# A change to a kernel

A Trainium2 kernel in Tile for eight cores. Each change is traced through the code before it is run; then its result is given, and at the end why.

## The inputs

From the reference program:

~~~python
kernel_name = 'mk_prb_d1_jaxref_r8_b42707'
_drawn_inputs = setup_float32
def setup_float32(seed: int=0):
    np.random.seed(seed)
    _w = jnp.asarray
    def _L0_attn_setup():
        import jax, jax.numpy as jnp
        import numpy as np
        B, T, D, R = (4, 256, 128, 32)
        key = jax.random.key(0)
        kx, ku = jax.random.split(key)
        x = jax.random.normal(kx, (B, T, D), dtype=jnp.float32)
        U = jax.random.normal(ku, (D, R), dtype=jnp.float32) * 0.05
        return {'x': x, 'U': U}
    _L0_attn_in = _L0_attn_setup()
    def _L0_ffn_setup():
        import jax, jax.numpy as jnp
        import numpy as np
        B, S, H = (4, 256, 128)
        E, K = (8, 2)
        I_R, I_S = (4 * H, 8 * H)
        CAP_FACTOR = 1.25
        SCALE = 1.0
        key = jax.random.key(0)
        ks = jax.random.split(key, 9)
        std = 0.02
        return {'x': jax.random.normal(ks[0], (B, S, H), jnp.float32), 'router_w': std * jax.random.normal(ks[1], (E, H), jnp.float32), 'rg': std * jax.random.normal(ks[2], (E, H, I_R), jnp.float32), 'ru': std * jax.random.normal(ks[3], (E, H, I_R), jnp.float32), 'rd': std * jax.random.normal(ks[4], (E, I_R, H), jnp.float32), 'sg': std * jax.random.normal(ks[5], (H, I_S), jnp.float32), 'su': std * jax.random.normal(ks[6], (H, I_S), jnp.float32), 'sd': std * jax.random.normal(ks[7], (I_S, H), jnp.float32)}
    _L0_ffn_in = _L0_ffn_setup()
    _d = {'L0_attn_x': _L0_attn_in['x'], 'L0_attn_U': _L0_attn_in['U'], 'L0_ffn_router_w': _L0_ffn_in['router_w'], 'L0_ffn_rg': _L0_ffn_in['rg'], 'L0_ffn_ru': _L0_ffn_in['ru'], 'L0_ffn_rd': _L0_ffn_in['rd'], 'L0_ffn_sg': _L0_ffn_in['sg'], 'L0_ffn_su': _L0_ffn_in['su'], 'L0_ffn_sd': _L0_ffn_in['sd']}
    _x0 = _d['L0_attn_x']
    _d['L0_attn_x'] = jax.random.normal(jax.random.fold_in(jax.random.key(0), 1), (4, 512, 128), dtype=_x0.dtype)
    del _x0
    return _d
def setup_float32(seed=0):
    import zlib
    import numpy as np
    out = dict(_drawn_inputs(seed))
    spreads = {}
    factors = {'L0_attn_U': 8.0,
     'L0_ffn_router_w': 8.0,
     'L0_ffn_rg': 8.0,
     'L0_ffn_ru': 8.0,
     'L0_ffn_rd': 8.0,
     'L0_ffn_sg': 6.802,
     'L0_ffn_su': 6.762,
     'L0_ffn_sd': 6.765}
    for name, (base, spread) in spreads.items():
        noise = np.random.default_rng([zlib.crc32(name.encode()), seed]).standard_normal(out[name].shape)
        drawn = base * np.exp(spread * noise) if base else spread * noise
        out[name] = jnp.asarray(drawn.astype(out[name].dtype))
    for name, factor in factors.items():
        out[name] = (out[name] * factor).astype(out[name].dtype)
    return out
def setup_inputs():
    return {k: jnp.asarray(v).astype(jnp.bfloat16) for k, v in setup_float32(0).items()}
~~~

## The kernel

This version passes the check below.

~~~python
import concourse.bass as bass
from concourse import mybir
A = mybir.AluOpType
F = mybir.ActivationFunctionType
AX = mybir.AxisListType
BF = mybir.dt.bfloat16
FH = mybir.dt.float16
FP = mybir.dt.float32
ENG = mybir.EngineType
CAP = 320
CHUNKS = [(0, 128), (128, 128), (256, 64)]
BIG = 512.0
OFFMAX = 400.0
LN_EPS = 1e-5
RMS_EPS = 1.1920928955078125e-07
NR = 130
def input_shard_spec():
    return {
        "L0_attn_x": (("core_a", "core_b"), "hbm", None),
        "L0_ffn_rg": (("core_a", "core_b", "hbm"), None, None),
        "L0_ffn_ru": (("core_a", "core_b", "hbm"), None, None),
        "L0_ffn_rd": (("core_a", "core_b", "hbm"), None, None),
    }
def kernel(tc, ins, outs):
    nc = tc.nc
    with (
        tc.sbuf_pool(name="sb", bufs=1) as sb,
        tc.psum_pool(name="ps", bufs=1) as ps,
        tc.manual_schedule(engines={ENG.PE, ENG.Activation, ENG.DVE, ENG.Pool, ENG.SP}),
    ):
        body(tc, nc, sb, ps, ins, outs)
def body(tc, nc, sb, ps, ins, outs):
    V, G, T, SC = nc.vector, nc.gpsimd, nc.tensor, nc.scalar
    x_d = ins["L0_attn_x"][:, :, :].rearrange("a t h -> (a t) h")
    out_d = outs[0][:, :, :].flatten_outer_dims().rearrange("(r p i) h -> p r (i h)", r=8, i=2)
    def S(shape, dtype, name):
        return sb.tile(shape, dtype, name=name)
    def P(shape, dtype, name, tag, bufs):
        return ps.tile(shape, dtype, name=name, tag=tag, bufs=bufs)
    x = S([128, 2, 128], BF, "x")
    nc.sync.dma_start(out=x[:], in_=x_d.rearrange("(i p) h -> p i h", i=2))
    SC.preload_act_table(F.Silu)
    rw = S([8, 128], BF, "rw")
    SC.dma_start(out=rw[:], in_=ins["L0_ffn_router_w"][:, :])
    sg = S([128, 1024], BF, "sg")
    nc.sync.dma_start(out=sg[:], in_=ins["L0_ffn_sg"][:, :])
    su = S([128, 1024], BF, "su")
    nc.sync.dma_start(out=su[:], in_=ins["L0_ffn_su"][:, :])
    u = S([128, 128], BF, "u")
    nc.sync.dma_start(out=u[:, 0:32], in_=ins["L0_attn_U"][:, :])
    rga = S([128, 512], BF, "rga")
    rgb = S([128, 512], BF, "rgb")
    rua = S([128, 512], BF, "rua")
    rub = S([128, 512], BF, "rub")
    for ta, tb, name in ((rga, rgb, "L0_ffn_rg"), (rua, rub, "L0_ffn_ru")):
        src = ins[name][:, :, :].rearrange("e h i -> h (e i)")
        nc.sync.dma_start(out=ta[1:128, :], in_=src[0:127, :])
        nc.sync.dma_start(out=ta[0:1, :], in_=src[127:128, :])
        nc.sync.dma_start(out=tb[:], in_=src[127:128, :].to_broadcast([128, 512]))
    rd = S([128, 4, 128], BF, "rd")
    sd = S([128, 8, 128], BF, "sd")
    xr = S([128, 2, 128], BF, "xr")
    ones_b = S([128, 128], BF, "ones_b")
    V.memset(ones_b[:], 1.0)
    wz = S([128, 512], BF, "wz")
    V.memset(wz[:], 0.0)
    pid_v = V.partition_id()
    ident = S([128, 128], BF, "ident")
    G.affine_select(out=ident[:], in_=ones_b[:], pattern=[[-1, 128]], compare_op=A.is_equal,
                    fill=0.0, base=0, channel_multiplier=1)
    tri_i = S([128, 128], BF, "tri_i")
    G.affine_select(out=tri_i[:], in_=ones_b[:], pattern=[[1, 128]], compare_op=A.is_ge,
                    fill=0.0, base=0, channel_multiplier=-1)
    nhalf = S([128, 4], FP, "nhalf")
    G.memset(nhalf[:], -0.5)
    iota_c = S([128, 128, 8], BF, "iota_c")
    G.iota(iota_c[:], [[1, 128], [0, 8]], base=1, channel_multiplier=0,
           allow_small_or_imprecise_dtypes=True)
    cidx = S([128, 3], FP, "cidx")
    G.iota(cidx[:], [[128, 3]], base=int(BIG) + 1, channel_multiplier=1,
           allow_small_or_imprecise_dtypes=True)
    identh = S([128, 128], FH, "identh")
    G.tensor_copy(identh[:], ident[:])
    rmask = S([128, 32], FP, "rmask")
    V.memset(rmask[:, 0:16], 1.0)
    V.memset(rmask[:, 16:32], 0.0)
    zero16 = S([128, 16], FP, "zero16")
    V.memset(zero16[:], 0.0)
    offs = S([128, 17], FP, "offs")
    V.memset(offs[:, 0:1], 0.0)
    nones = S([32, 128], FP, "nones")
    V.memset(nones[:], 0.0)
    for c in (32, 64, 96):
        V.memset(nones[:, c:c + 1], -0.5)
    kq = S([128, 256], BF, "kq")
    qt = S([97, 256], BF, "qt")
    pwarm = P([128, 512], FP, "pwarm", "b", 1)
    def warm(n, cols=128):
        for _ in range(n):
            T.matmul(pwarm[:, 0:cols], lhsT=ones_b[:], rhs=wz[:, 0:cols], start=True, stop=True)
    msg = S([128, 32], BF, "msg")
    msg_all = S([128, 8, 32], BF, "msg_all")
    xw = S([128, 2 * NR + 16], BF, "xw")
    xw_all = S([128, 8, 2 * NR + 16], BF, "xw_all")
    xn = xw[:, 0:2 * NR].rearrange("p (i f) -> p i f", i=2)
    xn_all = xw_all[:, :, 0:2 * NR].rearrange("p r (i f) -> p r i f", i=2)
    kq_all = S([128, 8, 256], BF, "kq_all")
    eo = [S([n, 128], BF, f"eo{k}") for k, (_, n) in enumerate(CHUNKS)]
    eo_all = [S([n, 8, 128], BF, f"eo_all{k}") for k, (_, n) in enumerate(CHUNKS)]
    fin = S([128, 256], BF, "fin")
    fin_all = S([128, 8, 256], BF, "fin_all")
    V.memset(xn[:, :, 0:1], 0.0)
    V.memset(xn[:, :, 129:130], 1.0)
    V.memset(u[:, 32:128], 0.0)
    V.memset(qt[0:64, :], 0.0)
    V.memset(qt[64:97, :], 1.0)
    pid_t = T.partition_id()
    warm(2, 384)
    warm(1, 256)
    shared = [msg_all[:], xw_all[:], kq_all[:]] + [t[:] for t in eo_all] + [fin_all[:]]
    with tc.collective(replica_groups=[list(range(8))], shared_outs=shared, sems=8) as cc:
        s_msg, s_xa, s_xb, s_kq, s_e0, s_e1, s_e2, s_fin = cc.sems
        s_e = [s_e0, s_e1, s_e2]
        pid_g = G.partition_id()
        def bcast(dst, src, sem):
            n = cc.remote_dma_broadcast_einops(dst, src, remote_sem=sem, repeat="R p f -> S p R f")
            cc.wait_inc(sem, n, acquire=[dst])
        pxt = P([128, 2, 128], BF, "pxt", "sm", 2)
        for i in range(2):
            T.transpose(pxt[:, i], x[:, i], ident[:])
        prw = P([128, 8], BF, "prw", "sm", 2)
        T.transpose(prw[:], rw[:], ident[0:8, 0:8])
        xt = S([128, 2, 128], BF, "xt")
        rwt = S([128, 8], BF, "rwt")
        SC.copy(xt[:], pxt[:])
        SC.copy(rwt[:], prw[:])
        warm(5)
        st = S([128, 2, 6], FP, "st")
        mv = S([128, 2, 2], FP, "mv")
        for i in range(2):
            V.bn_stats(st[:, i], x[:, i])
        for i in range(2):
            V.bn_aggr(mv[:, i], st[:, i])
        pv = S([128, 4], FP, "pv")
        V.tensor_scalar(pv[:, 0:2], mv[:, :, 1], LN_EPS, None, A.add)
        V.tensor_scalar(pv[:, 2:4], mv[:, :, 1], 1.0 + RMS_EPS, RMS_EPS * LN_EPS, A.mult, A.add)
        rs = S([128, 4], FP, "rs")
        G.tensor_tensor(rs[:], pv[:], nhalf[:], A.pow)
        pws = P([128, 8], FP, "pws", "sm", 2)
        T.matmul(pws[:], lhsT=ones_b[:], rhs=rwt[:], start=True, stop=True)
        pl = P([128, 2, 8], FP, "pl", "a", 1)
        for i in range(2):
            T.matmul(pl[:, i], lhsT=xt[:, i], rhs=rwt[:], start=True, stop=True)
        warm(9)
        corr = S([128, 2, 8], FP, "corr")
        V.tensor_tensor(corr[:], pws[:].unsqueeze(1).to_broadcast([128, 2, 8]),
                        mv[:, :, 0:1].to_broadcast([128, 2, 8]), A.mult)
        lg = S([128, 2, 8], FP, "lg")
        m8 = S([128, 2, 8], FP, "m8")
        V.tensor_tensor(lg[:], pl[:], corr[:], A.subtract)
        for i in range(2):
            V.max(m8[:, i], lg[:, i])
        sel = S([128, 2, 8], BF, "sel")
        V.tensor_tensor(sel[:], lg[:], m8[:, :, 1:2].to_broadcast([128, 2, 8]), A.is_ge)
        pp = P([128, 2, 8], FP, "pp", "sm", 2)
        T.matmul(pp[:], lhsT=tri_i[:], rhs=sel[:], start=True, stop=True)
        pc = P([128, 16], FP, "pc", "a", 1)
        T.matmul(pc[:], lhsT=ones_b[:], rhs=sel[:].rearrange("p i e -> p (i e)"), start=True, stop=True)
        warm(2)
        sm = S([128, 2], FP, "sm")
        zb = S([128, 2], FP, "zb")
        V.tensor_tensor(sm[:], m8[:, :, 0], m8[:, :, 1], A.add)
        V.scalar_tensor_tensor(zb[:], sm[:], -0.5, rs[:, 2:4], A.mult, A.mult)
        th = S([128, 2, 8], FP, "th")
        for i in range(2):
            SC.activation(th[:, i], lg[:, i], F.Tanh, scale=rs[:, 2 + i:3 + i], bias=zb[:, i:i + 1])
        V.tensor_tensor(msg[:, 0:16].rearrange("p (i e) -> p i e", i=2), pp[:], sel[:], A.mult)
        V.tensor_copy(msg[:, 16:32], pc[:])
        bcast(msg_all[:], msg[:], s_msg)
        V.tensor_scalar(xn[:, 0, 1:129], x[:, 0], mv[:, 0, 0:1], rs[:, 0:1], A.subtract, A.mult)
        bcast(xw_all[:, :, 0:NR], xw[:, 0:NR], s_xa)
        V.tensor_scalar(xn[:, 1, 1:129], x[:, 1], mv[:, 1, 0:1], rs[:, 1:2], A.subtract, A.mult)
        V.tensor_scalar(xw[:, 2 * NR:], th[:].rearrange("p i e -> p (i e)"), 0.5, 0.5, A.mult, A.add)
        bcast(xw_all[:, :, NR:], xw[:, NR:], s_xb)
        qbig = S([128, 2, 8], FP, "qbig")
        V.scalar_tensor_tensor(qbig[:], pp[:], BIG, sel[:], A.add, A.mult)
        pxn = P([128, 2, 128], BF, "pxn", "sm", 2)
        for i in range(2):
            T.transpose(pxn[:, i], xn[:, i, 1:129], ident[:])
        warm(2)
        xnt = S([128, 256], BF, "xnt")
        SC.copy(xnt[:], pxn[:].rearrange("p i t -> p (i t)"))
        hs = S([128, 8, 256], BF, "hs")
        sgs = S([128, 8, 256], BF, "sgs")
        pus, pgs = [], []
        def shared_mm(c, tags=(("gu", 4), ("gu", 4))):
            pg = P([128, 2, 256], FP, f"pg{c}", *tags[0])
            pu = P([128, 2, 256], FP, f"pu{c}", *tags[1])
            pgs.append(pg)
            pus.append(pu)
            for j in range(2):
                T.matmul(pg[:, j], lhsT=sg[:, 2 * c + j::8], rhs=xnt[:], start=True, stop=True)
            for j in range(2):
                T.matmul(pu[:, j], lhsT=su[:, 2 * c + j::8], rhs=xnt[:], start=True, stop=True)
        def shared_silu(c):
            SC.activation(sgs[:, 2 * c:2 * c + 2], pgs[c][:], F.Silu)
            if c < 2:
                sus = S([128, 2, 256], BF, f"sus{c}")
                SC.copy(sus[:], pus[c][:])
                pus[c] = sus
        def shared_mult(c, eng):
            eng.tensor_tensor(hs[:, 2 * c:2 * c + 2], sgs[:, 2 * c:2 * c + 2], pus[c][:], A.mult)
        py = P([128, 256], FP, "py", "sm", 2)
        T.matmul(py[:], lhsT=u[:], rhs=xnt[:], start=True, stop=True)
        shared_mm(0)
        SC.copy(kq[0:32], py[0:32])
        shared_silu(0)
        shared_mm(1)
        qc = S([128, 2, 8, 2], BF, "qc")
        for j in (1, 0):
            V.tensor_copy(qc[:, j], msg_all[:].rearrange("p r (k i e) -> p k r i e", k=2, i=2)[:, j, :, :, bass.ds(pid_v, 1)]
                          .rearrange("p r i o -> p r (i o)"))
        V.tensor_tensor_scan(offs[:, 1:17], qc[:, 1].rearrange("p r i -> p (r i)"), zero16[:], 0.0, A.add, A.add)
        offi = S([128, 16], mybir.dt.int32, "offi")
        V.tensor_scalar(offi[:], offs[:, 0:16], float(CAP), None, A.min)
        oh = S([128, 128, 16], BF, "oh")
        for h in range(2):
            V.tensor_tensor(oh[:, :, 8 * h:8 * h + 8], iota_c[:],
                            qc[:, 0, 4 * h:4 * h + 4].rearrange("p r i -> p (r i)").unsqueeze(1).to_broadcast([128, 128, 8]),
                            A.is_equal)
        _, first = nc.values_load_multi_w_load_instructions(
            offi[0:1, :], engines=(ENG.PE,), min_val=0, max_val=CAP,
            skip_runtime_bounds_check_because="sums of counts, capped by the min above")
        own = S([128, 8, 16], FP, "own")
        G.tensor_tensor(own[:].rearrange("p e (r i) -> p e r i", i=2),
                        msg_all[:].rearrange("p r (k i e) -> p k e r i", k=2, i=2)[:, 1],
                        rmask[:, bass.ds(16 - 2 * pid_g, 16)].rearrange("p (r i) -> p r i", i=2)
                        .unsqueeze(1).to_broadcast([128, 8, 8, 2]), A.mult)
        ysq = S([32, 256], FP, "ysq")
        G.tensor_tensor(ysq[:], kq[0:32], kq[0:32], A.mult)
        rgd = S([128, 512], BF, "rgd")
        rud = S([128, 512], BF, "rud")
        G.tensor_tensor(rgd[:], rga[:], rgb[:], A.subtract)
        V.tensor_copy(xn_all[:, :, :, 0], xw_all[:, :, 2 * NR:].rearrange("p r (i e) -> p r i e", i=2)
                      [:, :, :, bass.ds(pid_v, 1)].rearrange("p r i o -> p r (i o)"))
        offo = S([128, 2, 8], FP, "offo")
        V.tensor_reduce(offo[:, 0], own[:], AX.X, A.add)
        V.tensor_tensor(rud[:], rua[:], rub[:], A.subtract)
        V.tensor_tensor(offo[:, 1], offo[:, 0], msg[:, 16:24], A.add)
        gpos = S([128, 2, 8], FH, "gpos")
        pn = P([128, 256], FP, "pn", "sm", 2)
        T.matmul(pn[:], lhsT=u[:], rhs=xnt[:], start=True, stop=False)
        shared_silu(1)
        SC.dma_start(out=rd[:], in_=ins["L0_ffn_rd"][:, :, :].rearrange("e (p k) h -> p (e k) h", k=4))
        SC.dma_start(out=sd[:], in_=ins["L0_ffn_sd"][:, :].rearrange("(p k) h -> p k h", k=8))
        SC.dma_start(out=xr[:], in_=x_d.rearrange("(p i) h -> p i h", i=2))
        pg2 = P([128, 2, 256], FP, "pg2", "gu", 4)
        for j in range(2):
            T.matmul(pg2[:, j], lhsT=sg[:, 4 + j::8], rhs=xnt[:], start=True, stop=True)
        T.matmul(pn[:], lhsT=nones[:], rhs=ysq[:], start=False, stop=True)
        SC.copy(kq[:], pn[:])
        V.tensor_tensor(kq[96:97, :], pn[96:97, :], kq[96:97, :], A.subtract)
        V.scalar_tensor_tensor(gpos[:], offo[:], OFFMAX, qbig[:], A.min, A.add)
        shared_mult(0, G)
        G.tensor_copy(qt[0:33], kq[0:33])
        G.memset(kq[32:33, :], 1.0)
        bcast(kq_all[0:97], kq[0:97], s_kq)
        shared_mult(1, G)
        SC.activation(sgs[:, 4:6], pg2[:], F.Silu)
        pxg = P([128, 512], FP, "pxg", "sm", 2)
        T.matmul(pxg[:], lhsT=ones_b[:], rhs=wz[:], start=True, stop=False)
        posb = S([128, 8, 2, 128], FH, "posb")
        pbs = {}
        def pos_mm(e2, tag):
            pb = P([128, 2, 2, 128], FP, f"pb{e2}", tag, 1)
            pbs[e2] = pb
            for j in range(2):
                for i in range(2):
                    e = e2 * 2 + j
                    T.matmul(pb[:, j, i], lhsT=gpos[:, i, e:e + 1].to_broadcast([128, 128]), rhs=identh[:], start=True, stop=True)
        def pos_copy(e2):
            SC.copy(posb[:, 2 * e2:2 * e2 + 2], pbs[e2][:])
        for t in range(16):
            T.matmul(pxg[:, bass.ds(first[t], 128)], lhsT=xn_all[:, t // 2, t % 2, 0:128], rhs=oh[:, :, t],
                     start=False, stop=(t == 15))
        pu2 = P([128, 2, 256], FP, "pu2", "gu", 4)
        for j in range(2):
            T.matmul(pu2[:, j], lhsT=su[:, 4 + j::8], rhs=xnt[:], start=True, stop=True)
        pgs.append(pg2)
        pus.append(pu2)
        shared_mm(3, (("a", 1), ("b", 1)))
        xgt = S([128, CAP], BF, "xgt")
        SC.copy(xgt[:, 0:128], pxg[:, 0:128])
        V.tensor_copy(xgt[:, 128:320], pxg[:, 128:320])
        shared_mult(2, V)
        shared_silu(3)
        shared_mult(3, V)
        eg = [S([128, 4, n], BF, f"eg{k}") for k, (_, n) in enumerate(CHUNKS)]
        eh = [S([128, 4, n], BF, f"eh{k}") for k, (_, n) in enumerate(CHUNKS)]
        wv = S([128, 3], FP, "wv")
        pe, peg, peu = [None] * 3, [None] * 3, [None] * 3
        def gate_up(k):
            c0, n = CHUNKS[k]
            peg[k] = P([128, 4, n], FP, f"peg{k}", "gu", 4)
            peu[k] = P([128, 4, n], FP, f"peu{k}", "gu", 4)
            for j in range(4):
                T.matmul(peg[k][:, j], lhsT=rgd[:, j::4], rhs=xgt[:, c0:c0 + n], start=True, stop=True)
            for j in range(4):
                T.matmul(peu[k][:, j], lhsT=rud[:, j::4], rhs=xgt[:, c0:c0 + n], start=True, stop=True)
        def silu_mult(k):
            SC.activation(eg[k][:], peg[k][:], F.Silu)
            V.tensor_tensor(eh[k][:], eg[k][:], peu[k][:], A.mult)
        def weights():
            pw = P([128, 3], FP, "pw", "sm", 2)
            for k, (c0, n) in enumerate(CHUNKS):
                T.matmul(pw[0:n, k:k + 1], lhsT=xgt[:, c0:c0 + n], rhs=ident[:, 0:1], start=True, stop=True)
            V.tensor_copy(wv[:, 0:2], pw[:, 0:2])
            V.tensor_copy(wv[0:64, 2:3], pw[0:64, 2:3])
        def down(k):
            n = CHUNKS[k][1]
            pe[k] = P([n, 128], FP, f"pe{k}", "sm", 2)
            for j in range(4):
                T.matmul(pe[k][:], lhsT=eh[k][:, j], rhs=rd[:, j], start=(j == 0), stop=(j == 3))
        def send(k):
            n = CHUNKS[k][1]
            V.tensor_scalar(eo[k][:], pe[k][:], wv[0:n, k:k + 1], None, A.mult)
            bcast(eo_all[k][:], eo[k][:], s_e[k])
        gk = [S([n, 8, 256], BF, f"g{k}") for k, (_, n) in enumerate(CHUNKS)]
        def combine_onehot(k, h):
            n = CHUNKS[k][1]
            a, b = 4 * h, 4 * h + 4
            V.tensor_scalar(gk[k][:, a:b].rearrange("p e t -> p (e t)"), posb[0:n, a:b].rearrange("p e i t -> p (e i t)"),
                            cidx[0:n, k:k + 1], None, A.is_equal)
        gate_up(0)
        weights()
        gate_up(1)
        silu_mult(0)
        pos_mm(0, "a")
        silu_mult(1)
        pos_copy(0)
        down(0)
        send(0)
        pos_mm(1, "b")
        gate_up(2)
        silu_mult(2)
        pos_copy(1)
        pos_mm(2, "a")
        down(1)
        send(1)
        pos_copy(2)
        pos_mm(3, "b")
        down(2)
        send(2)
        pos_copy(3)
        kb = (pid_t // 2) * 2
        pr = S([128, 4, 256], BF, "pr")
        for c in range(2):
            psc = P([128, 2, 256], FP, f"psc{c}", "gu", 4)
            for j in range(2):
                T.matmul(psc[:, j], lhsT=kq_all[0:97, bass.ds(kb + c, 1), j * 128:(j + 1) * 128].rearrange("p r t -> p (r t)"),
                         rhs=qt[:], start=True, stop=True)
            SC.activation(pr[:, 2 * c:2 * c + 2], psc[:], F.Exp, scale=2.0)
        for k, h in ((0, 0), (1, 0), (0, 1), (1, 1), (2, 0), (2, 1)):
            combine_onehot(k, h)
        po = [P([128, 128], FP, "po0", "a", 1), P([128, 128], FP, "po1", "b", 1)]
        for i in range(2):
            for k in range(8):
                T.matmul(po[i][:], lhsT=hs[:, k, i::2], rhs=sd[:, k], start=(k == 0), stop=False)
        def combine(k):
            for i in range(2):
                for e in range(8):
                    T.matmul(po[i][:], lhsT=gk[k][:, e, i::2], rhs=eo_all[k][:, e], start=False, stop=(k == 2 and e == 7))
        combine(0)
        base = S([128, 2, 128], FP, "base")
        rinv = S([128, 2], FP, "rinv")
        for i in range(2):
            pav = P([128, 129], FP, f"pav{i}", "sm", 2)
            for j in range(4):
                T.matmul(pav[:], lhsT=pr[:, j, i::2],
                         rhs=xn_all[:, bass.ds(kb + j // 2, 1), j % 2, 1:130].rearrange("p r h -> p (r h)"),
                         start=(j == 0), stop=(j == 3))
            V.reciprocal(rinv[:, i:i + 1], pav[:, 128:129])
            V.scalar_tensor_tensor(base[:, i], pav[:, 0:128], rinv[:, i:i + 1], xr[:, i], A.mult, A.add)
        combine(1)
        combine(2)
        for i in range(2):
            V.tensor_tensor(fin[:, i * 128:(i + 1) * 128], base[:, i], po[i][:], A.add)
        bcast(fin_all[:], fin[:], s_fin)
    nc.sync.dma_start(out=out_d, in_=fin_all[:])
~~~

## The check

Each version is built for the chip and then run in the instruction-level simulator with its race detector on. The run must end, and the outputs must be finite and agree with the reference within bounds. A version can fail by a data race, a semaphore race, a deadlock, NaN or inf, wrong values, a read of memory that it has not written, or a refusal by the build. The simulator fills memory that was never written with NaN and refuses most reads of bytes that still belong to an earlier tile. Tile gives a tile its slot at its first write; tiles of one tag take their slots in the order in which the code first writes them, while other ready work may be reordered; a deadlock over slots is found when the kernel is built.

## Change 1, to the kernel above

~~~diff
--- before.py
+++ after.py
@@ -204,7 +204,7 @@
                 T.matmul(pu[:, j], lhsT=su[:, 2 * c + j::8], rhs=xnt[:], start=True, stop=True)
         def shared_silu(c):
             SC.activation(sgs[:, 2 * c:2 * c + 2], pgs[c][:], F.Silu)
-            if c < 2:
+            if c == 0:
                 sus = S([128, 2, 256], BF, f"sus{c}")
                 SC.copy(sus[:], pus[c][:])
                 pus[c] = sus
@@ -231,48 +231,58 @@
         _, first = nc.values_load_multi_w_load_instructions(
             offi[0:1, :], engines=(ENG.PE,), min_val=0, max_val=CAP,
             skip_runtime_bounds_check_because="sums of counts, capped by the min above")
+        pn = P([128, 256], FP, "pn", "sm", 2)
+        T.matmul(pn[:], lhsT=u[:], rhs=xnt[:], start=True, stop=False)
+        ysq = S([32, 256], FP, "ysq")
+        G.tensor_tensor(ysq[:], kq[0:32], kq[0:32], A.mult)
+        pg2 = P([128, 2, 256], FP, "pg2", "gu", 4)
+        pu2 = P([128, 2, 256], FP, "pu2", "gu", 4)
+        pg3 = P([128, 2, 256], FP, "pg3", "a", 1)
+        pu3 = P([128, 2, 256], FP, "pu3", "b", 1)
+        pgs += [pg2, pg3]
+        pus += [pu2, pu3]
+        rest = [(pg3, sg, 6), (pg3, sg, 7), (pu3, su, 6), (pu3, su, 7), (pg2, sg, 4), (pg2, sg, 5), (pu2, su, 4), (pu2, su, 5)]
+        def rest_mm():
+            t, wt, k = rest.pop(0)
+            T.matmul(t[:, k % 2], lhsT=wt[:, k::8], rhs=xnt[:], start=True, stop=True)
+        rest_mm()
+        rest_mm()
+        T.matmul(pn[:], lhsT=nones[:], rhs=ysq[:], start=False, stop=True)
         own = S([128, 8, 16], FP, "own")
         G.tensor_tensor(own[:].rearrange("p e (r i) -> p e r i", i=2),
                         msg_all[:].rearrange("p r (k i e) -> p k e r i", k=2, i=2)[:, 1],
                         rmask[:, bass.ds(16 - 2 * pid_g, 16)].rearrange("p (r i) -> p r i", i=2)
                         .unsqueeze(1).to_broadcast([128, 8, 8, 2]), A.mult)
-        ysq = S([32, 256], FP, "ysq")
-        G.tensor_tensor(ysq[:], kq[0:32], kq[0:32], A.mult)
         rgd = S([128, 512], BF, "rgd")
         rud = S([128, 512], BF, "rud")
         G.tensor_tensor(rgd[:], rga[:], rgb[:], A.subtract)
         V.tensor_copy(xn_all[:, :, :, 0], xw_all[:, :, 2 * NR:].rearrange("p r (i e) -> p r i e", i=2)
                       [:, :, :, bass.ds(pid_v, 1)].rearrange("p r i o -> p r (i o)"))
+        V.tensor_tensor(rud[:], rua[:], rub[:], A.subtract)
         offo = S([128, 2, 8], FP, "offo")
         V.tensor_reduce(offo[:, 0], own[:], AX.X, A.add)
-        V.tensor_tensor(rud[:], rua[:], rub[:], A.subtract)
-        V.tensor_tensor(offo[:, 1], offo[:, 0], msg[:, 16:24], A.add)
         gpos = S([128, 2, 8], FH, "gpos")
-        pn = P([128, 256], FP, "pn", "sm", 2)
-        T.matmul(pn[:], lhsT=u[:], rhs=xnt[:], start=True, stop=False)
         shared_silu(1)
         SC.dma_start(out=rd[:], in_=ins["L0_ffn_rd"][:, :, :].rearrange("e (p k) h -> p (e k) h", k=4))
         SC.dma_start(out=sd[:], in_=ins["L0_ffn_sd"][:, :].rearrange("(p k) h -> p k h", k=8))
         SC.dma_start(out=xr[:], in_=x_d.rearrange("(p i) h -> p i h", i=2))
-        pg2 = P([128, 2, 256], FP, "pg2", "gu", 4)
-        for j in range(2):
-            T.matmul(pg2[:, j], lhsT=sg[:, 4 + j::8], rhs=xnt[:], start=True, stop=True)
-        T.matmul(pn[:], lhsT=nones[:], rhs=ysq[:], start=False, stop=True)
         SC.copy(kq[:], pn[:])
+        shared_mult(1, V)
+        V.tensor_tensor(offo[:, 1], offo[:, 0], msg[:, 16:24], A.add)
         V.tensor_tensor(kq[96:97, :], pn[96:97, :], kq[96:97, :], A.subtract)
         V.scalar_tensor_tensor(gpos[:], offo[:], OFFMAX, qbig[:], A.min, A.add)
-        shared_mult(0, G)
         G.tensor_copy(qt[0:33], kq[0:33])
         G.memset(kq[32:33, :], 1.0)
         bcast(kq_all[0:97], kq[0:97], s_kq)
-        shared_mult(1, G)
-        SC.activation(sgs[:, 4:6], pg2[:], F.Silu)
+        shared_mult(0, G)
+        shared_silu(3)
+        shared_silu(2)
         pxg = P([128, 512], FP, "pxg", "sm", 2)
         T.matmul(pxg[:], lhsT=ones_b[:], rhs=wz[:], start=True, stop=False)
         posb = S([128, 8, 2, 128], FH, "posb")
         pbs = {}
         def pos_mm(e2, tag):
-            pb = P([128, 2, 2, 128], FP, f"pb{e2}", tag, 1)
+            pb = P([128, 2, 2, 128], FP, f"pb{e2}", *tag)
             pbs[e2] = pb
             for j in range(2):
                 for i in range(2):
@@ -283,18 +293,13 @@
         for t in range(16):
             T.matmul(pxg[:, bass.ds(first[t], 128)], lhsT=xn_all[:, t // 2, t % 2, 0:128], rhs=oh[:, :, t],
                      start=False, stop=(t == 15))
-        pu2 = P([128, 2, 256], FP, "pu2", "gu", 4)
-        for j in range(2):
-            T.matmul(pu2[:, j], lhsT=su[:, 4 + j::8], rhs=xnt[:], start=True, stop=True)
-        pgs.append(pg2)
-        pus.append(pu2)
-        shared_mm(3, (("a", 1), ("b", 1)))
+            if t % 2 == 1 and rest:
+                rest_mm()
+        shared_mult(3, V)
         xgt = S([128, CAP], BF, "xgt")
         SC.copy(xgt[:, 0:128], pxg[:, 0:128])
         V.tensor_copy(xgt[:, 128:320], pxg[:, 128:320])
         shared_mult(2, V)
-        shared_silu(3)
-        shared_mult(3, V)
         eg = [S([128, 4, n], BF, f"eg{k}") for k, (_, n) in enumerate(CHUNKS)]
         eh = [S([128, 4, n], BF, f"eh{k}") for k, (_, n) in enumerate(CHUNKS)]
         wv = S([128, 3], FP, "wv")
@@ -331,24 +336,31 @@
             a, b = 4 * h, 4 * h + 4
             V.tensor_scalar(gk[k][:, a:b].rearrange("p e t -> p (e t)"), posb[0:n, a:b].rearrange("p e i t -> p (e i t)"),
                             cidx[0:n, k:k + 1], None, A.is_equal)
+        po = P([128, 2, 128], FP, "po", "a", 1)
+        def shared_down(i):
+            for k in range(8):
+                T.matmul(po[:, i], lhsT=hs[:, k, i::2], rhs=sd[:, k], start=False, stop=False)
+        pos_mm(0, ("b", 1))
         gate_up(0)
         weights()
+        T.matmul(po[:].rearrange("p i h -> p (i h)"), lhsT=ones_b[:], rhs=wz[:, 0:256], start=True, stop=False)
         gate_up(1)
+        pos_copy(0)
         silu_mult(0)
-        pos_mm(0, "a")
+        pos_mm(1, ("b", 1))
+        pos_copy(1)
         silu_mult(1)
-        pos_copy(0)
         down(0)
         send(0)
-        pos_mm(1, "b")
         gate_up(2)
         silu_mult(2)
-        pos_copy(1)
-        pos_mm(2, "a")
+        pos_mm(2, ("b", 1))
+        pos_copy(2)
+        shared_down(0)
         down(1)
         send(1)
-        pos_copy(2)
-        pos_mm(3, "b")
+        pos_mm(3, ("b", 1))
+        shared_down(1)
         down(2)
         send(2)
         pos_copy(3)
@@ -362,14 +374,10 @@
             SC.activation(pr[:, 2 * c:2 * c + 2], psc[:], F.Exp, scale=2.0)
         for k, h in ((0, 0), (1, 0), (0, 1), (1, 1), (2, 0), (2, 1)):
             combine_onehot(k, h)
-        po = [P([128, 128], FP, "po0", "a", 1), P([128, 128], FP, "po1", "b", 1)]
-        for i in range(2):
-            for k in range(8):
-                T.matmul(po[i][:], lhsT=hs[:, k, i::2], rhs=sd[:, k], start=(k == 0), stop=False)
         def combine(k):
             for i in range(2):
                 for e in range(8):
-                    T.matmul(po[i][:], lhsT=gk[k][:, e, i::2], rhs=eo_all[k][:, e], start=False, stop=(k == 2 and e == 7))
+                    T.matmul(po[:, i], lhsT=gk[k][:, e, i::2], rhs=eo_all[k][:, e], start=False, stop=(k == 2 and i == 1 and e == 7))
         combine(0)
         base = S([128, 2, 128], FP, "base")
         rinv = S([128, 2], FP, "rinv")
@@ -384,6 +392,6 @@
         combine(1)
         combine(2)
         for i in range(2):
-            V.tensor_tensor(fin[:, i * 128:(i + 1) * 128], base[:, i], po[i][:], A.add)
+            V.tensor_tensor(fin[:, i * 128:(i + 1) * 128], base[:, i], po[:, i], A.add)
         bcast(fin_all[:], fin[:], s_fin)
     nc.sync.dma_start(out=out_d, in_=fin_all[:])
~~~

### Trace

1. Hunks in order.
 - `shared_silu`: the SBUF copy of `pus[c]` is kept only for c == 0; `pu1` now stays in PSUM (tag "gu").
 - Middle hunk: `pn` moves up. `pg2`, `pu2` ("gu"), `pg3` ("a") and `pu3` ("b") are declared together, and `rest` holds eight matmuls. `ysq` moves before `own`. `shared_mult(1)` goes from G to V, and `shared_mult(0, G)` goes after the kq broadcast. `shared_silu(3)` and `shared_silu(2)` come before `pxg`.
 - The `pxg` loop issues `rest_mm()` on odd t. `shared_mult(3, V)` moves before `xgt`.
 - `pos_mm` takes a (tag, bufs) tuple, and all four `pb` tiles use ("b", 1).
 - `po` becomes one tile [128, 2, 128] in tag "a", zeroed by a `wz` matmul with start=True. `shared_down` and `combine` then accumulate with start=False.

2. PSUM budget. Tags are "b" 1, "sm" 2, "a" 1 and "gu" 4, eight banks in all. `pb` is 2·2·128·4 = 2048 bytes, one bank. `po` is 2·128·4 = 1024 bytes. `pg3` and `pu3` are 2·256·4 = 2048 bytes. No tag gains a slot, so space is unchanged.

3. Can G read `pu1`? `shared_mult(1, V)` runs on VectorE, with one PSUM input (`pu1`) and one SBUF input (`sgs`). The Trainium skill's PSUM page allows at most one PSUM tensor input for VectorE and none for GpSimd. `shared_mult(0, G)` reads `pus[0]`, which `shared_silu(0)` replaced with `sus0` in SBUF. Both are legal.

4. List indices. After `shared_mm(0)` and `shared_mm(1)`, `pgs` = [pg0, pg1]; `+= [pg2, pg3]` makes indices 2 and 3 right. `shared_silu(3)` reads `pgs[3]` = pg3 into `sgs[:, 6:8]`, and `shared_silu(2)` reads pg2 into `sgs[:, 4:6]`. The mults match. In `rest`, `t[:, k % 2]` with k = 6, 7, 4, 5 gives j = 0, 1, 0, 1, and `wt[:, k::8]` equals the old `2 * c + j::8`. The values match.

5. When are the `rest` tiles written? The list is pg3 (6, 7), pu3 (6, 7), pg2 (4, 5), pu2 (4, 5). Two calls precede the second `pn` matmul, so pg3 is complete. The other six run at t = 1, 3, 5, 7, 9, 11: pu3, pu3, pg2, pg2, pu2, pu2. Then `rest` is empty.
 The call `shared_silu(2)` stands in the code before the `pxg` loop and reads pg2, which is written inside that loop, at t = 5 and t = 7. In program order the read of pg2 precedes its first write.

6. Does anything order that read after the writes? Tile traces dependencies as instructions are issued in the Python code: a read takes its RAW edge from earlier recorded writes. At `shared_silu(2)` no write to pg2 has been recorded. `rest_mm()` was called exactly twice before it, at `rest_mm()` / `rest_mm()`, and both popped pg3 entries. A third call between is needed, so the lines between are read again: the `own` block, `rgd`, `xn_all`, `rud`, `offo`, `gpos`, `shared_silu(1)`, the DMAs, `SC.copy(kq[:], pn[:])`, `shared_mult(1, V)`, the kq steps, `bcast`, `shared_mult(0, G)`, `shared_silu(3)`. None calls `rest_mm`.
 So the activation on `pgs[2][:]` names a tile that has never been written. Tile gives a slot at the first write, so at this read pg2 has none. No later line repairs `sgs[:, 4:6]`: `shared_mult(2, V)` reads it after the loop without another silu.

7. What form does the failure take? The read comes before any writer, under `tc.manual_schedule(engines={...Activation...})`, which keeps ScalarE's instructions in code order. If the builder lets it through, the bank holds NaN or an earlier "gu" tile's bytes, and the simulator refuses such a read. If the builder itself rejects a read of a tile with no slot, that is still a read of unwritten memory. A wait on the later matmuls would be needed for right values, and nothing printed makes a read wait for a later write. Could it be a deadlock instead? That would need the read to depend on the matmul, an edge opposite to code order.

8. Remaining places, the slot order of "gu": pg0, pu0, pg1, pu1 fill four slots; pg2 takes pg0's, freed by `shared_silu(0)`; pu2 takes pu0's, freed by the `sus0` copy. Then peg0 and peu0 take pg1 and pu1, freed by `shared_silu(1)` and `shared_mult(1, V)`. peg1 and peu1 need pg2 and pu2, freed by their last accesses, the matmul at t = 7 and `shared_mult(2, V)`, both before `gate_up(1)`. That closes.

9. Tag "a": pl, pc, pg3, po. pc is read by the copy into `msg` early. po is first written by the `wz` matmul after `weights()`, once `shared_silu(3)` has read pg3. Tag "b": pwarm, pu3, pb0 to pb3. pb0 waits on `shared_mult(3, V)`, which needs `sgs[:, 6:8]` and pu3. pb1 waits on `pos_copy(0)`, coded before it; pb2 on `pos_copy(1)`; pb3 on `pos_copy(2)`. No cycle.
 Tag "sm": py, then pn, then pxg. pn now comes before the `ysq` matmul, which reads `kq[0:32]` written by `SC.copy(kq[0:32], py[0:32])`. py frees after that copy. The two open pn halves, with pg3 matmuls between, are in different banks.

10. The `po` group: the `wz` matmul with start=True over columns 0 to 255 clears the bank's bits and writes 1·0 = 0, setting the bits of those 256 columns on all quadrants. Per the PSUM page, later matmuls without `first_mm` add where the bit is set, so both halves i = 0, 1 accumulate onto zero. No second start=True enters that bank. `shared_down(0)` reads all of `hs`, whose four mults are earlier in code, and `sd`, loaded by DMA. Sound, given right `hs`.

11. The qt and kq order: `G.tensor_copy(qt[0:33], kq[0:33])` and the memset of `kq[32:33]` keep their order before `bcast`. `offo[:, 1]` moves after `shared_mult(1, V)` but still before `gpos`, its only reader. `xgt` readers are unchanged.

12. Weighing. Slots, accumulation bits and operand rules close. The line `shared_silu(2)` before the `pxg` loop does not: it reads pg2, whose first writes are the `rest_mm()` calls at t = 5 and t = 7. It is met on every schedule, since the code order itself puts the read first. The forecast is a read of memory never written, with a build-time deadlock over the slot as the lesser alternative.

Verdict before the run: it reads memory that it has not written, or goes out of bounds (chance of passing: 3 in 100).

### Result

The version read memory that it had not written, or went out of bounds.

~~~text
concourse.bass_interp.WorkerFailure: Worker process crashed during simulation: 1 (exit code 1), 2 (exit code 1), 3 (exit code 1), 4 (exit code 1), 5 (exit code 1), 6 (exit code 1), 7 (exit code 1), 8 (exit code 1)
Worker 1 raised RuntimeError: Attempt to read data for psum tensor pg2_334 (id: 15) accessed memory that's potentially conflicting with
- pg0_272 (line 39, id: 10)
(The other workers' errors are in this exception's `raised`, and on stderr.)
~~~

## Trying a fix

Steps 5 and 6 found it: pg2_334 (id 15) is read by `shared_silu(2)` before its first write, so pg0_272 (id 10, allocated at line 39) still owns the bytes. The silu must follow the `pxg` loop, which holds both pg2 matmuls, and precede `shared_mult(2, V)`.

~~~diff
--- before.py
+++ after.py
@@ -277,5 +277,4 @@
         shared_mult(0, G)
         shared_silu(3)
-        shared_silu(2)
         pxg = P([128, 512], FP, "pxg", "sm", 2)
         T.matmul(pxg[:], lhsT=ones_b[:], rhs=wz[:], start=True, stop=False)
@@ -296,4 +295,5 @@
             if t % 2 == 1 and rest:
                 rest_mm()
+        shared_silu(2)
         shared_mult(3, V)
         xgt = S([128, CAP], BF, "xgt")
~~~

Both pg2 matmuls, at t = 5 and t = 7, now precede the silu in code, so the read gets its dependency and slot. ScalarE runs it before the `xgt` copy, and it waits for nothing that this copy supplies. pg2 is still released before `gate_up(1)`, so four "gu" slots suffice. The remaining risk lies in what the crash hid: the single-bank `po` group and the reordered "b" tiles. Both close when traced. Chance of passing: 90 in 100.

The patched version passed the check.

The pass confirms that the early activation was the fault, and nothing it hid failed; the patched version was not run on a chip. The patch cures the order and adds no more than is needed: the silu still waits only for its own tile's writes. It gives up only the silu's place ahead of the `pxg` loop. The try's sentence that the silu must follow the `pxg` loop is too strict: a place inside the loop after the `rest_mm()` call at t = 7 would also put it after both writes of pg2. The `po` and "b" hunks passed together, and none is proven alone.

## Why change 1 failed

The rule is stated under "The check": a tile gets its slot at its first write, and the simulator refuses most reads of bytes that still belong to an earlier tile. The kernel before the change wrote both halves of `pg2` before `SC.activation(sgs[:, 4:6], pg2[:], F.Silu)`, and that order protected the read.

The result on a chip would be wrong too (not run): by the code, `sgs[:, 4:6]` would come from another tile's gate values, and `shared_mult(2, V)` feeds them into `hs`.

The trace in hindsight. The forecast was right, by the right cause. Steps 5 and 6 decided it, and both hold but for one count in step 6.

Four phrases are false, none of them decisive. Step 6 says that a third call of `rest_mm` is needed; the third and fourth calls pop `pu3` entries, so the first write to `pg2` is the fifth call, and both halves need the sixth. Step 9 says "the `ysq` matmul, which reads `kq[0:32]`". That matmul reads `nones` and `ysq`; `kq[0:32]` is read by the `G.tensor_tensor` that writes `ysq`. The last sentence of step 9, as worded, puts the two `pn` halves in different banks; both matmuls write `pn[:]`, and it is `pg3`, in tag "a", that lies in another bank. Step 10 says that `shared_down(0)` reads all of `hs`; `hs[:, k, i::2]` with i = 0 takes only the even columns of each of the eight blocks.

The result settles step 7's open form: the simulator refused the read as another tile's bytes, and step 8's reuse of pg0's slot by `pg2` is confirmed. The build-time deadlock left open in step 12 did not occur. The patched version's pass agrees with steps 8 to 10, which found no fault in the slots or in the `po` group.

To carry over. When matmuls are moved into a queue drained later by a loop, count the pops before each reader of a queued tile, and check that the reader's line stands after the pop that writes the last part it reads.
